# A change to a kernel

A Trainium2 kernel in raw Bass. Each change is traced through the code before it is run; then its result is given, and at the end why.

## The inputs

From the reference program:

~~~python
kernel_name = 'mk_seq_postln_d1_jaxref_r8_ede411'
_drawn_inputs = setup_inputs
def setup_inputs(seed: int=0):
    np.random.seed(seed)
    _w = jnp.asarray
    def _L0_attn_setup():
        import jax, jax.numpy as jnp
        import numpy as np
        IN_FEATURES = 256
        HEAD_NUM = 64
        D = IN_FEATURES // HEAD_NUM
        SCALE = float(np.sqrt(D))
        key = jax.random.key(seed)
        ks = jax.random.split(key, 9)
        F = IN_FEATURES
        x = jax.random.normal(ks[0], (4, 128, F), dtype=jnp.float32)
        w = lambda k: jax.random.normal(k, (F, F), dtype=jnp.float32) * 0.02
        b = lambda k: jax.random.normal(k, (F,), dtype=jnp.float32) * 0.01
        return {'x': x, 'Wq': w(ks[1]), 'bq': b(ks[2]), 'Wk': w(ks[3]), 'bk': b(ks[4]), 'Wv': w(ks[5]), 'bv': b(ks[6]), 'Wo': w(ks[7]), 'bo': b(ks[8])}
    _L0_attn_in = _L0_attn_setup()
    def _L0_ffn_setup():
        import jax, jax.numpy as jnp
        import numpy as np
        GROUP_SIZE = 64
        def ternary_quant(w_fp32, g=GROUP_SIZE):
            w = w_fp32.astype(jnp.bfloat16)
            w_g = w.reshape(-1, g)
            scale = jnp.clip(jnp.mean(jnp.abs(w_g), axis=-1, keepdims=True), 1e-08, None)
            q = jnp.clip(jnp.round(w_g / scale), -1, 1)
            w_hat = (q * scale).reshape(w.shape)
            return w + jax.lax.stop_gradient(w_hat - w)
        def rms_norm(x):
            eps = jnp.finfo(x.dtype).eps.astype(jnp.float32)
            xf = x.astype(jnp.float32)
            inv = jax.lax.rsqrt(jnp.mean(xf * xf, axis=-1, keepdims=True) + eps)
            return (xf * inv).astype(x.dtype)
        key = jax.random.key(seed)
        k1, k2, k3 = jax.random.split(key, 3)
        B, S, D = (2, 256, 256)
        H = 4 * D
        x = jax.random.normal(k1, (B, S, D), dtype=jnp.float32).astype(jnp.bfloat16)
        w_gate_up = jax.random.normal(k2, (2 * H, D), dtype=jnp.float32) * 0.02
        w_proj = jax.random.normal(k3, (D, H), dtype=jnp.float32) * 0.02
        return {'x': x, 'w_gate_up': w_gate_up, 'w_proj': w_proj}
    _L0_ffn_in = _L0_ffn_setup()
    _d = {'L0_attn_x': _L0_attn_in['x'], 'L0_attn_Wq': _L0_attn_in['Wq'], 'L0_attn_bq': _L0_attn_in['bq'], 'L0_attn_Wk': _L0_attn_in['Wk'], 'L0_attn_bk': _L0_attn_in['bk'], 'L0_attn_Wv': _L0_attn_in['Wv'], 'L0_attn_bv': _L0_attn_in['bv'], 'L0_attn_Wo': _L0_attn_in['Wo'], 'L0_attn_bo': _L0_attn_in['bo'], 'L0_ffn_w_gate_up': _L0_ffn_in['w_gate_up'], 'L0_ffn_w_proj': _L0_ffn_in['w_proj']}
    _x0 = _d['L0_attn_x']
    _d['L0_attn_x'] = jax.random.normal(jax.random.fold_in(jax.random.key(seed), 1), (4, 256, 256), dtype=_x0.dtype)
    del _x0
    return _d
def setup_inputs(seed=0):
    import zlib
    import numpy as np
    out = dict(_drawn_inputs(seed))
    spreads = {}
    factors = {'L0_attn_Wq': 8.0,
     'L0_attn_bq': 8.0,
     'L0_attn_Wk': 8.0,
     'L0_attn_bk': 64.0,
     'L0_attn_Wv': 7.458,
     'L0_attn_bv': 8.0,
     'L0_attn_Wo': 6.632,
     'L0_attn_bo': 26.852}
    for name, (base, spread) in spreads.items():
        noise = np.random.default_rng([zlib.crc32(name.encode()), seed]).standard_normal(out[name].shape)
        drawn = base * np.exp(spread * noise) if base else spread * noise
        out[name] = jnp.asarray(drawn.astype(out[name].dtype))
    for name, factor in factors.items():
        out[name] = (out[name] * factor).astype(out[name].dtype)
    return out
~~~

## The kernel

This version passes the check below.

~~~python
from contextlib import ExitStack
import numpy as np
import concourse.bass as bass
from concourse import mybir
ALU = mybir.AluOpType
ACT = mybir.ActivationFunctionType
AX_X = mybir.AxisListType.X
F32 = mybir.dt.float32
F32R = mybir.dt.float32r
BF16 = mybir.dt.bfloat16
U16 = mybir.dt.uint16
P = 128
BANK = 512
LN_EPS = 1e-5
RMS_EPS = float(np.finfo(np.float32).eps)
SCALE_FLOOR = 1e-8
GROUP = 64
SIGN_BIT, MAGNITUDE_BITS, BF16_TWO = 0x8000, 0x7FFF, 0x4000
def post_norm_layer(nc: bass.Bass, x, xT, wq, bq, wk, bk, wv, bv, wo, bo, w_gu, w_proj, out):
    B, S, F = x.shape
    ROWS = B * S
    TILES = ROWS // P
    FK = F // P
    ST = S // P
    HEADS = 4
    HD = F // HEADS
    STEPS = B * HEADS
    GU_CHUNKS = w_gu.shape[1]
    PR_CHUNKS = w_proj.shape[1] * F // BANK
    CHUNKS = GU_CHUNKS + PR_CHUNKS
    H = GU_CHUNKS * BANK // FK // 2
    UNITS = H // S
    G = B * UNITS
    WARM_UP = 7
    SCORE_SCALE = 1.0 / float(np.sqrt(HEADS))
    with ExitStack() as ctx:
        def sb(name, shape, dt):
            return ctx.enter_context(nc.sbuf_tensor(name, shape, dt))
        def sem(name):
            return ctx.enter_context(nc.semaphore(name))
        x_T = sb("x_T", [P, FK, ROWS], F32)
        x_rows = sb("x_rows", [P, TILES, F], F32)
        wq_s, wk_s, wv_s, wo_s = (sb(n, [P, FK, F], F32) for n in ("wq_s", "wk_s", "wv_s", "wo_s"))
        bq_s, bk_s = (sb(n, [P, FK], F32) for n in ("bq_s", "bk_s"))
        bq_half = sb("bq_half", [P, FK], F32)
        bv_s = sb("bv_s", [P, 2, F], F32)
        bo_s = sb("bo_s", [P, 2, F], F32)
        q_T = sb("q_T", [P, FK, ROWS], F32)
        k_T = sb("k_T", [P, FK, ROWS], F32)
        v_rows = sb("v_rows", [P, TILES, F], F32)
        probs = sb("probs", [P, 4, ST, S], F32)
        probs_T = sb("probs_T", [P, 4, ST, S], F32)
        feats_T = sb("feats_T", [P, 2, FK, S], F32)
        x1_pre = sb("x1_pre", [P, ST, F], F32)
        x1_rows = sb("x1_rows", [P, TILES, F], F32)
        x1T_hi = sb("x1T_hi", [P, FK, ROWS], F32R)
        x1T_lo = sb("x1T_lo", [P, FK, ROWS], F32R)
        neg_max = sb("neg_max", [P, STEPS, ST], F32)
        row_sum = sb("row_sum", [P, STEPS, ST], F32)
        inv_sum = sb("inv_sum", [P, STEPS, ST], F32)
        w_raw = sb("w_raw", [P, GU_CHUNKS, BANK], F32)
        w_bf = sb("w_bf", [P, CHUNKS, BANK], BF16)
        w_abs = sb("w_abs", [P, CHUNKS, BANK], BF16)
        w_half = sb("w_half", [P, CHUNKS, BANK], BF16)
        s_half = sb("s_half", [P, 2, 2, BANK], BF16)
        w_tern = sb("w_tern", [P, 4, 2, BANK], BF16)
        w_fin = sb("w_fin", [P, CHUNKS, BANK], F32R)
        table_load = sb("table_load", [P, 1], F32)
        ident = sb("ident", [P, P], F32)
        group_mean = sb("group_mean", [P, P], BF16)
        ones = sb("ones", [P, 1], F32)
        half_pow = sb("half_pow", [P, 2], F32)
        ln1_stats = sb("ln1_stats", [P, TILES, 6], F32)
        ln1_mv = sb("ln1_mv", [P, TILES, 2], F32)
        ln1_ve = sb("ln1_ve", [P, TILES], F32)
        ln1_rstd = sb("ln1_rstd", [P, TILES], F32)
        h = q_T[:, 0, :].rearrange("p (a n) -> p a n", a=2)
        h_square = w_raw[:, 0:UNITS, :]
        square_sum = w_raw[:, UNITS, :]
        square_fold = w_raw[:, UNITS + 1, 0:S]
        hT_hi = sb("hT_hi", [P, 2, BANK], F32R)
        hT_lo = sb("hT_lo", [P, 2, BANK], F32R)
        rms_ve = sb("rms_ve", [P, TILES], F32)
        rms_inv = sb("rms_inv", [P, TILES], F32)
        z = k_T[:, 0, :].rearrange("p (a t n) -> p a t n", a=2, t=ST)
        ln2_stats = sb("ln2_stats", [P, TILES, 6], F32)
        ln2_mv = sb("ln2_mv", [P, TILES, 2], F32)
        ln2_ve = sb("ln2_ve", [P, TILES], F32)
        ln2_rstd = sb("ln2_rstd", [P, TILES], F32)
        out_rows = x_rows
        bank = [ctx.enter_context(nc.psum_tensor(f"bank{i}", [P, BANK], F32)) for i in range(8)]
        proj_bank = bank[0:2]
        score_bank = bank[2:4]
        trans_bank = bank[4:6]
        feat_bank = bank[6]
        attn_bank = bank[7]
        y_bank = [bank[4:6], bank[6:8]]
        out_bank = [attn_bank] * (B - 1) + [feat_bank]
        in_xT = [sem("in_xT0"), sem("in_xT1")]
        in_xT_rest = sem("in_xT_rest")
        in_wq = [sem("in_wq0"), sem("in_wq1")]
        in_wk, in_wv, in_wo = sem("in_wk"), sem("in_wv"), sem("in_wo")
        in_bias = sem("in_bias")
        in_bv, in_bo, in_x = sem("in_bv"), sem("in_bo"), sem("in_x")
        in_w = [sem(f"in_w{i}") for i in range(3)]
        consts = sem("consts")
        table_loaded = sem("table_loaded")
        mean_ready = sem("mean_ready")
        bq_ready = sem("bq_ready")
        xbo_ready = sem("xbo_ready")
        proj_ready = sem("proj_ready")
        qk_ready = sem("qk_ready")
        v_ready = sem("v_ready")
        scores_ready = sem("scores_ready")
        max_ready = sem("max_ready")
        exp_done = sem("exp_done")
        inv_ready = sem("inv_ready")
        norm_done = sem("norm_done")
        pt_ready = sem("pt_ready")
        pt_taken = sem("pt_taken")
        pv_done = sem("pv_done")
        feats_ready = sem("feats_ready")
        attn_ready = sem("attn_ready")
        x1_pre_ready = sem("x1_pre_ready")
        ln1_seq = sem("ln1_seq")
        ln1_pow = sem("ln1_pow")
        x1_ready = sem("x1_ready")
        x1T_ready = sem("x1T_ready")
        x1T_hi_ready = sem("x1T_hi_ready")
        x1T_lo_ready = sem("x1T_lo_ready")
        wb_ready = sem("wb_ready")
        bits_ready = sem("bits_ready")
        scale_read = sem("scale_read")
        scale_ready = sem("scale_ready")
        mask_ready = sem("mask_ready")
        tern_ready = sem("tern_ready")
        ste_seq = sem("ste_seq")
        w_final = sem("w_final")
        gate_ready = sem("gate_ready")
        up_ready = sem("up_ready")
        silu_done = sem("silu_done")
        h_ready = sem("h_ready")
        hi_ready = sem("hi_ready")
        lo_ready = sem("lo_ready")
        sq_ready = sem("sq_ready")
        sum_seq = sem("sum_seq")
        ss_ready = sem("ss_ready")
        down_done = sem("down_done")
        rms_seq = sem("rms_seq")
        rms_pow = sem("rms_pow")
        z_ready = sem("z_ready")
        ln2_seq = sem("ln2_seq")
        ln2_pow = sem("ln2_pow")
        out_ready = sem("out_ready")
        stored = sem("stored")
        PAIRS = CHUNKS // 2
        plan = {-1: [("q", 0, 0), ("k", 0, 0), ("q", 0, 1)], 0: [("k", 0, 1)], 1: [("v", 0, 0)],
                4: [("v", 0, 1)], 5: [("q", 1, 0)], 6: [("k", 1, 0)], 8: [("q", 1, 1)], 9: [("k", 1, 1)],
                10: [("v", 1, 0)], 12: [("v", 1, 1)]}
        BF16_STEP = [0, 2, 4, 6, 8, 10]
        MEAN_STEP = [3, 5, 7, 9, 11, 13]
        for q, n in enumerate(MEAN_STEP):
            for u in range(2):
                plan[n + u] = plan.get(n + u, []) + [("scale", 2 * q + u, 0)]
        PV_STEP = [5, 7, 9, 11, 13, 15, 16, 17]
        FEATS_STEP = [8, 12, 16, 18]
        OUT_STEP = [9, 13, 18, 19]
        NORM1_STEP = [10, 15, 19, 20]
        X1T_STEP = [12, 17, 20, 21]
        uses, fill = [], {}
        for n in sorted(plan):
            fill[n] = range(len(uses), len(uses) + len(plan[n]))
            uses += plan[n]
        freed, counts = [], {"qk": 0, "v": 0, "scale": 0}
        for kind, _, _ in uses:
            which = "qk" if kind in "qk" else kind
            counts[which] += 1
            freed.append(({"qk": qk_ready, "v": v_ready, "scale": scale_read}[which], counts[which]))
        GU_BLOCKS = BANK // P
        def squares_read(g):
            return 4 * (g // UNITS) + max(1, g % UNITS)
        def use_of(kind, a, i):
            return uses.index((kind, a, i))
        def qk_value(kind, half, ct):
            return freed[use_of(kind, half, ct)][1]
        def sum_of_squares(b):
            return y_bank[b % 2][0][:, F:F + ST] if b < B - 1 else proj_bank[0][:, 0:ST]
        block = ctx.enter_context(nc.Block())
        @block.sync
        def _(sp):
            halfs = [slice(0, ROWS // 2), slice(ROWS // 2, ROWS)]
            for k in range(FK):
                sp.dma_start(x_T[:, k, halfs[0]], xT[:, k, halfs[0]]).then_inc(in_xT[k], 16)
            sp.dma_start(wk_s[:, :, :], wk.rearrange("(k p) n -> p k n", p=P)).then_inc(in_wk, 16)
            for i in range(2):
                sp.dma_start(bv_s[:, i, :], bv.partition_broadcast(P)).then_inc(in_bv, 16)
            sp.dma_start(w_raw[:, 0:4, :], w_gu[:, 0:4, :]).then_inc(in_w[0], 16)
            sp.dma_start(x_T[:, :, halfs[1]], xT[:, :, halfs[1]]).then_inc(in_xT_rest, 16)
            sp.dma_start(w_raw[:, 4:8, :], w_gu[:, 4:8, :]).then_inc(in_w[1], 16)
            sp.dma_start(wo_s[:, :, :], wo.rearrange("(k p) n -> p k n", p=P)).then_inc(in_wo, 16)
            sp.dma_start(x_rows[:, :, :], x.rearrange("b (t p) f -> p (b t) f", p=P)).then_inc(in_x, 16)
            for i in range(2):
                sp.dma_start(bo_s[:, i, :], bo.partition_broadcast(P)).then_inc(in_bo, 16)
            sp.wait_ge(wb_ready, 2)
            sp.dma_start(w_raw[:, 0:4, :].rearrange("p c n -> p (c n)"),
                         w_proj.rearrange("p k d -> p (k d)")).then_inc(in_w[2], 16)
            y_dram = out.rearrange("b (t p) f -> (b t) p f", p=P)
            for i in range(TILES):
                sp.wait_ge(out_ready, i + 1)
                sp.dma_start(y_dram[i], out_rows[:, i, :]).then_inc(stored, 16)
            sp.wait_ge(stored, 16 * TILES)
        @block.scalar
        def _(act):
            for k in range(FK):
                act.dma_start(wq_s[:, k, :], wq[k * P:(k + 1) * P, :]).then_inc(in_wq[k], 16)
            act.dma_start(bq_s[:, :], bq).then_inc(in_bias, 16)
            act.dma_start(bk_s[:, :], bk).then_inc(in_bias, 16)
            act.dma_start(wv_s[:, :, :], wv.rearrange("(k p) n -> p k n", p=P)).then_inc(in_wv, 16)
            def take_qk(p):
                kind, half, ct = uses[p]
                act.wait_ge(proj_ready, p + 1)
                cols = slice(half * BANK, half * BANK + BANK)
                if kind == "q":
                    act.activation(q_T[:, ct, cols], proj_bank[p % 2][:, :], ACT.Identity,
                                   bias=bq_half[:, ct:ct + 1], scale=SCORE_SCALE).then_inc(qk_ready, 1)
                else:
                    act.activation(k_T[:, ct, cols], proj_bank[p % 2][:, :], ACT.Identity,
                                   bias=bk_s[:, ct:ct + 1]).then_inc(qk_ready, 1)
            def exponentials(n):
                act.wait_ge(max_ready, n + 1)
                if n >= 4:
                    act.wait_ge(pt_ready, n - 3)
                for st in range(ST):
                    act.activation(probs[:, n % 4, st, :], score_bank[n % 2][:, st * S:(st + 1) * S],
                                   ACT.Exp, bias=neg_max[:, n, st:st + 1],
                                   accum_out=row_sum[:, n, st:st + 1]).then_inc(exp_done, 1)
            def take_pt(n):
                act.wait_ge(pt_ready, n + 1)
                if n >= 4:
                    act.wait_ge(pv_done, n // 2 - 1)
                act.copy(probs_T[:, n % 4, :, :].rearrange("p k s -> p (k s)"),
                         trans_bank[n % 2][:, :]).then_inc(pt_taken, 1)
            def take_feats(b):
                act.wait_ge(pv_done, 2 * b + 2)
                if b >= 2:
                    act.wait_ge(attn_ready, b - 1)
                act.copy(feats_T[:, b % 2, :, :].rearrange("p k s -> p (k s)"),
                         feat_bank[:, :]).then_inc(feats_ready, 1)
            def split_x1T(b):
                act.wait_ge(x1T_ready, b + 1)
                act.copy(x1T_hi[:, :, b * S:(b + 1) * S],
                         out_bank[b][:, :].rearrange("p (k s) -> p k s", k=FK)).then_inc(x1T_hi_ready, 1)
            def weights_bf16(q):
                act.wait_ge(in_w[q // 2], 16)
                c = 2 * q % GU_CHUNKS
                act.copy(w_bf[:, 2 * q:2 * q + 2, :], w_raw[:, c:c + 2, :]).then_inc(wb_ready, 1)
            def take_scale(p):
                c = uses[p][1]
                act.wait_ge(proj_ready, p + 1)
                if c >= 4:
                    act.wait_ge(tern_ready, c // 2 - 1)
                act.mul(s_half[:, c // 2 % 2, c % 2, :], proj_bank[p % 2][:, :], 0.5).then_inc(scale_read, 1)
            def silu(g):
                act.wait_ge(gate_ready, g + 1)
                if g >= 2:
                    act.wait_ge(lo_ready, g - 1)
                    act.wait_ge(sq_ready, g - 1)
                act.activation(h[:, g % 2, :], proj_bank[g % 2][:, :], ACT.Silu).then_inc(silu_done, 1)
            def round_h(g):
                act.wait_ge(h_ready, g + 1)
                if g >= 2:
                    act.wait_ge(down_done, ST * (g - 1))
                act.copy(hT_hi[:, g % 2, :], h[:, g % 2, :]).then_inc(hi_ready, 1)
            def squares(g):
                if g >= UNITS:
                    act.wait_ge(sum_seq, squares_read(g - UNITS))
                elif g == 0:
                    act.wait_ge(wb_ready, PAIRS)
                act.activation(h_square[:, g % UNITS, :], h[:, g % 2, :], ACT.Square).then_inc(sq_ready, 1)
            act.wait_ge(mean_ready, 2)
            act.activation(table_load[0:GROUP, :], group_mean[0:GROUP, 0:1], ACT.Exp).then_inc(table_loaded, 1)
            act.wait_ge(in_bias, 32)
            act.wait_ge(bq_ready, 1)
            for n in range(STEPS + G):
                g = n - STEPS
                for p in fill.get(n - 1, ()):
                    if uses[p][0] == "scale":
                        take_scale(p)
                    elif uses[p][0] in "qk":
                        take_qk(p)
                if 0 <= n - 3 < STEPS - 2:
                    take_pt(n - 3)
                if n in BF16_STEP:
                    weights_bf16(BF16_STEP.index(n))
                if n in FEATS_STEP:
                    take_feats(FEATS_STEP.index(n))
                if n - 1 in X1T_STEP and n - 1 < STEPS:
                    split_x1T(X1T_STEP.index(n - 1))
                if n < STEPS:
                    exponentials(n)
                if 0 <= g < G:
                    silu(g)
                if g == 0:
                    take_pt(STEPS - 2)
                    take_pt(STEPS - 1)
                if n in X1T_STEP and g >= 0:
                    split_x1T(X1T_STEP.index(n))
                if 0 <= g < G:
                    round_h(g)
                    squares(g)
        @block.vector
        def _(dve):
            dve.memset(group_mean[:, :], 0.0).then_inc(mean_ready, 1)
            dve.wait_ge(mean_ready, 1)
            for g in range(P // GROUP):
                part = slice(g * GROUP, (g + 1) * GROUP)
                dve.memset(group_mean[part, part], 1.0 / GROUP).then_inc(mean_ready, 1)
            dve.memset(w_tern[:, 0, 0, :], 0.0).then_inc(mean_ready, 1)
            dve.wait_ge(in_bias, 32)
            dve.tensor_scalar(bq_half[:, :], bq_s[:, :], SCORE_SCALE, None, ALU.mult).then_inc(bq_ready, 1)
            def take_v(p):
                _, half, i = uses[p]
                t = half * (TILES // 2) + 2 * i
                dve.wait_ge(proj_ready, p + 1)
                dve.wait_ge(in_bv, 32)
                dve.tensor_tensor(v_rows[:, t:t + 2, :].rearrange("p t n -> p (t n)"), proj_bank[p % 2][:, :],
                                  bv_s[:, :, :].rearrange("p t n -> p (t n)"), ALU.add).then_inc(v_ready, 1)
            def row_max(n):
                dve.wait_ge(scores_ready, n + 1)
                dve.tensor_reduce(neg_max[:, n, :], score_bank[n % 2][:, :].rearrange("p (t s) -> p t s", t=ST),
                                  AX_X, ALU.max, negate=True).then_inc(max_ready, 1)
            def normalise(n):
                dve.wait_ge(exp_done, 2 * n + 2)
                dve.reciprocal(inv_sum[:, n, :], row_sum[:, n, :]).then_inc(inv_ready, 1)
                dve.wait_ge(inv_ready, n + 1)
                for st in range(ST):
                    pr = probs[:, n % 4, st, :]
                    dve.tensor_scalar(pr, pr, inv_sum[:, n, st:st + 1], None, ALU.mult).then_inc(norm_done, 1)
            def weight_bits(q, part):
                cs = slice(2 * q, 2 * q + 2)
                wb = w_bf[:, cs, :]
                if part == 0:
                    dve.wait_ge(wb_ready, q + 1)
                    dve.tensor_scalar(w_abs[:, cs, :].bitcast(U16), wb.bitcast(U16), MAGNITUDE_BITS, None,
                                      ALU.bitwise_and).then_inc(bits_ready, 1)
                elif part == 1:
                    dve.wait_ge(bits_ready, 3 * q + 1)
                    dve.tensor_scalar(wb.bitcast(U16), wb.bitcast(U16), SIGN_BIT, BF16_TWO,
                                      ALU.bitwise_and, ALU.bitwise_or).then_inc(bits_ready, 1)
                    dve.tensor_scalar(w_half[:, cs, :], w_abs[:, cs, :], 0.5, None,
                                      ALU.mult).then_inc(bits_ready, 1)
            def ternary(q, part):
                cs = slice(2 * q, 2 * q + 2)
                sh, t = s_half[:, q % 2, :, :], w_tern[:, q % 4, :, :]
                if part == 0:
                    dve.wait_ge(scale_read, 2 * q + 2)
                    dve.tensor_scalar(sh, sh, SCALE_FLOOR_BF16 / 2, None, ALU.max).then_inc(scale_ready, 1)
                elif part == 1:
                    dve.wait_ge(scale_ready, q + 1)
                    if q >= 4:
                        dve.wait_ge(w_final, q - 3)
                    dve.tensor_tensor(t, w_abs[:, cs, :], sh, ALU.is_gt).then_inc(mask_ready, 1)
                else:
                    dve.wait_ge(mask_ready, q + 1)
                    dve.tensor_tensor(t, t, sh, ALU.mult).then_inc(tern_ready, 1)
            def norm1(b):
                ts = range(b * ST, (b + 1) * ST)
                dve.wait_ge(attn_ready, b + 1)
                dve.wait_ge(xbo_ready, b + 1)
                if b >= 1:
                    dve.wait_ge(x1_ready, ST * b)
                dve.tensor_tensor(x1_pre[:, :, :].rearrange("p t n -> p (t n)"), out_bank[b][:, :],
                                  x_rows[:, b * ST:(b + 1) * ST, :].rearrange("p t n -> p (t n)"),
                                  ALU.add).then_inc(x1_pre_ready, 1)
                dve.wait_ge(x1_pre_ready, b + 1)
                for st, t in enumerate(ts):
                    dve.bn_stats(ln1_stats[:, t, :], x1_pre[:, st, :]).then_inc(ln1_seq, 1)
                for st, t in enumerate(ts):
                    dve.wait_ge(ln1_seq, 5 * b + 1 + st)
                    dve.bn_aggr(ln1_mv[:, t, :], ln1_stats[:, t, :]).then_inc(ln1_seq, 1)
                dve.wait_ge(ln1_seq, 5 * b + 4)
                dve.tensor_scalar(ln1_ve[:, b * ST:(b + 1) * ST], ln1_mv[:, b * ST:(b + 1) * ST, 1],
                                  LN_EPS, None, ALU.add).then_inc(ln1_seq, 1)
            def norm1_apply(b):
                dve.wait_ge(ln1_pow, b + 1)
                for st in range(ST):
                    t = b * ST + st
                    dve.tensor_scalar(x1_rows[:, t, :], x1_pre[:, st, :], ln1_mv[:, t, 0:1],
                                      ln1_rstd[:, t:t + 1], ALU.subtract, ALU.mult).then_inc(x1_ready, 1)
            def split_x1T(b):
                dve.wait_ge(x1T_hi_ready, b + 1)
                dve.tensor_tensor(x1T_lo[:, :, b * S:(b + 1) * S],
                                  out_bank[b][:, :].rearrange("p (k s) -> p k s", k=FK),
                                  x1T_hi[:, :, b * S:(b + 1) * S].bitcast(F32),
                                  ALU.subtract).then_inc(x1T_lo_ready, 1)
            def gated(g):
                dve.wait_ge(silu_done, g + 1)
                dve.wait_ge(up_ready, g + 1)
                dve.tensor_tensor(h[:, g % 2, :], score_bank[g % 2][:, :], h[:, g % 2, :],
                                  ALU.mult).then_inc(h_ready, 1)
            def rest_of_h(g):
                dve.wait_ge(hi_ready, g + 1)
                if g >= 2:
                    dve.wait_ge(down_done, ST * (g - 1))
                dve.tensor_tensor(hT_lo[:, g % 2, :], h[:, g % 2, :], hT_hi[:, g % 2, :].bitcast(F32),
                                  ALU.subtract).then_inc(lo_ready, 1)
            def mean_square(b):
                dve.wait_ge(ss_ready, b + 1)
                dve.tensor_scalar(rms_ve[:, b * ST:(b + 1) * ST], sum_of_squares(b), 1.0 / H, RMS_EPS,
                                  ALU.mult, ALU.add).then_inc(rms_seq, 1)
            def add_ffn(b):
                dve.wait_ge(rms_pow, b + 1)
                if b >= 2:
                    dve.wait_ge(out_ready, ST * (b - 1))
                for st in range(ST):
                    t = b * ST + st
                    dve.wait_ge(down_done, ST * (UNITS * (b + 1) - 1) + st + 1)
                    dve.scalar_tensor_tensor(out=z[:, b % 2, st, :], in0=y_bank[b % 2][st][:, 0:F],
                                             scalar=rms_inv[:, t:t + 1], in1=x1_rows[:, t, :],
                                             op0=ALU.mult, op1=ALU.add).then_inc(z_ready, 1)
            def norm2(b):
                ts = range(b * ST, (b + 1) * ST)
                for st, t in enumerate(ts):
                    dve.wait_ge(z_ready, t + 1)
                    dve.bn_stats(ln2_stats[:, t, :], z[:, b % 2, st, :]).then_inc(ln2_seq, 1)
                for st, t in enumerate(ts):
                    dve.wait_ge(ln2_seq, 5 * b + 1 + st)
                    dve.bn_aggr(ln2_mv[:, t, :], ln2_stats[:, t, :]).then_inc(ln2_seq, 1)
                dve.wait_ge(ln2_seq, 5 * b + 4)
                dve.tensor_scalar(ln2_ve[:, b * ST:(b + 1) * ST], ln2_mv[:, b * ST:(b + 1) * ST, 1],
                                  LN_EPS, None, ALU.add).then_inc(ln2_seq, 1)
            def norm2_apply(b):
                dve.wait_ge(ln2_pow, b + 1)
                for st in range(ST):
                    t = b * ST + st
                    dve.tensor_scalar(out_rows[:, t, :], z[:, b % 2, st, :], ln2_mv[:, t, 0:1],
                                      ln2_rstd[:, t:t + 1], ALU.subtract, ALU.mult).then_inc(out_ready, 1)
            for n in range(STEPS + G + UNITS + 1):
                g = n - STEPS
                tern = [q for q in range(PAIRS) if n == MEAN_STEP[q] + 2]
                bits = [q for q in range(PAIRS) if n - 1 == BF16_STEP[q]]
                if n - 1 in X1T_STEP and n - 1 < STEPS:
                    split_x1T(X1T_STEP.index(n - 1))
                if n < STEPS:
                    row_max(n)
                if 1 <= n <= STEPS:
                    normalise(n - 1)
                if n in NORM1_STEP and g >= 0:
                    norm1(NORM1_STEP.index(n))
                if g == 0:
                    norm1_apply(1)
                if g >= UNITS + 2 and g % UNITS == 2:
                    mean_square(g // UNITS - 1)
                if g >= UNITS + 3 and g % UNITS == 3:
                    norm2(g // UNITS - 1)
                if g >= 2 * UNITS and g % UNITS == 0:
                    norm2_apply(g // UNITS - 2)
                if 0 <= g < G:
                    gated(g)
                for q in tern:
                    ternary(q, 0)
                for q in bits:
                    weight_bits(q, 0)
                for q in tern:
                    ternary(q, 1)
                for q in bits:
                    weight_bits(q, 1)
                for q in tern:
                    ternary(q, 2)
                for p in fill.get(n, ()):
                    if uses[p][0] == "v":
                        take_v(p)
                if n == X1T_STEP[0] - 1:
                    norm1_apply(0)
                if n in NORM1_STEP[0:2]:
                    norm1(NORM1_STEP.index(n))
                if n in X1T_STEP and g >= 0:
                    split_x1T(X1T_STEP.index(n))
                if n in NORM1_STEP and g >= 0:
                    norm1_apply(NORM1_STEP.index(n))
                if g >= UNITS + 2 and g % UNITS == 2:
                    add_ffn(g // UNITS - 1)
                if 0 <= g < G:
                    rest_of_h(g)
        @block.gpsimd
        def _(pool):
            pool.memset(ident[:, :], 0.0).then_inc(consts, 1)
            pool.memset(half_pow[:, :], -0.5).then_inc(consts, 1)
            pool.memset(ones[:, :], 1.0).then_inc(consts, 1)
            pool.wait_ge(consts, 3)
            pool.affine_select(out=ident[:, :], in_=ident[:, :], compare_op=ALU.not_equal, fill=1.0,
                               base=0, pattern=[[-1, P]], channel_multiplier=1).then_inc(consts, 1)
            def add_bo(b):
                xs = x_rows[:, b * ST:(b + 1) * ST, :]
                pool.tensor_tensor(xs, xs, bo_s[:, :, :], ALU.add).then_inc(xbo_ready, 1)
            def straight_through(q, part):
                cs = slice(2 * q, 2 * q + 2)
                t = w_tern[:, q % 4, :, :]
                if part == 0:
                    pool.wait_ge(tern_ready, q + 1)
                    pool.wait_ge(bits_ready, 3 * q + 3)
                    pool.tensor_tensor(t, t, w_half[:, cs, :], ALU.subtract).then_inc(ste_seq, 1)
                elif part == 1:
                    pool.wait_ge(ste_seq, 2 * q + 1)
                    pool.tensor_tensor(t, t, w_half[:, cs, :], ALU.add).then_inc(ste_seq, 1)
                else:
                    pool.wait_ge(ste_seq, 2 * q + 2)
                    pool.tensor_tensor(w_fin[:, cs, :], t, w_bf[:, cs, :], ALU.mult).then_inc(w_final, 1)
            def ln1_power(b):
                pool.wait_ge(ln1_seq, 5 * b + 5)
                pool.tensor_tensor(ln1_rstd[:, b * ST:(b + 1) * ST], ln1_ve[:, b * ST:(b + 1) * ST],
                                   half_pow[:, 0:ST], ALU.pow).then_inc(ln1_pow, 1)
            pool.wait_ge(in_x, 16)
            pool.wait_ge(in_bo, 32)
            add_bo(0)
            for q in range(PAIRS):
                straight_through(q, 0)
                straight_through(q, 1)
                if q == 2:
                    ln1_power(0)
                straight_through(q, 2)
                if q == 4:
                    ln1_power(1)
                if q + 1 < B:
                    add_bo(q + 1)
            def sum_squares(b, u):
                pool.wait_ge(sq_ready, UNITS * b + u + 1)
                if u == 1:
                    if b >= 1:
                        pool.wait_ge(sum_seq, 4 * b)
                    pool.tensor_tensor(square_sum[:, :], h_square[:, 0, :], h_square[:, 1, :],
                                       ALU.add).then_inc(sum_seq, 1)
                else:
                    pool.wait_ge(sum_seq, 4 * b + u - 1)
                    pool.tensor_tensor(square_sum[:, :], square_sum[:, :], h_square[:, u, :],
                                       ALU.add).then_inc(sum_seq, 1)
            def fold_squares(b, steps):
                pool.wait_ge(sum_seq, 4 * b + steps)
                if b >= 1:
                    pool.wait_ge(ss_ready, b)
                pool.tensor_tensor(square_fold[:, :], square_sum[:, 0:S], square_sum[:, S:2 * S],
                                   ALU.add).then_inc(sum_seq, 1)
            def rms_power(b):
                pool.wait_ge(rms_seq, b + 1)
                pool.tensor_tensor(rms_inv[:, b * ST:(b + 1) * ST], rms_ve[:, b * ST:(b + 1) * ST],
                                   half_pow[:, 0:ST], ALU.pow).then_inc(rms_pow, 1)
            def ln2_power(b):
                pool.wait_ge(ln2_seq, 5 * b + 5)
                pool.tensor_tensor(ln2_rstd[:, b * ST:(b + 1) * ST], ln2_ve[:, b * ST:(b + 1) * ST],
                                   half_pow[:, 0:ST], ALU.pow).then_inc(ln2_pow, 1)
            for b in range(B):
                if b >= 1:
                    rms_power(b - 1)
                sum_squares(b, 1)
                if b == 0:
                    ln1_power(2)
                sum_squares(b, 2)
                if b == 0:
                    ln1_power(3)
                if b >= 1:
                    ln2_power(b - 1)
                if b < B - 1:
                    sum_squares(b, 3)
                    fold_squares(b, 3)
                else:
                    fold_squares(b, 2)
            rms_power(B - 1)
            ln2_power(B - 1)
        @block.tensor
        def _(pe):
            def fill_bank(p):
                kind, a, i = uses[p]
                if p >= 2:
                    pe.wait_ge(*freed[p - 2])
                ps = proj_bank[p % 2]
                if kind == "scale":
                    pe.wait_ge(bits_ready, 3 * (a // 2) + 1)
                    last = pe.matmul(ps[:, :], group_mean[:, :], w_abs[:, a, :], start=True, stop=True)
                elif kind == "v":
                    for u in range(2):
                        t = a * (TILES // 2) + 2 * i + u
                        for k in range(FK):
                            last = pe.matmul(ps[:, u * F:(u + 1) * F], x_T[:, k, t * P:(t + 1) * P],
                                             wv_s[:, k, :], start=(k == 0), stop=(k == FK - 1))
                else:
                    w = wq_s if kind == "q" else wk_s
                    for k in range(FK):
                        if p == 0:
                            pe.wait_ge(in_xT[k], 16)
                            pe.wait_ge(in_wq[k], 16)
                        last = pe.matmul(ps[:, :], w[:, k, i * P:(i + 1) * P],
                                         x_T[:, k, a * BANK:(a + 1) * BANK], start=(k == 0), stop=(k == FK - 1))
                last.then_inc(proj_ready, 1)
            def scores(n):
                b, hd = n // HEADS, n % HEADS
                half, ct = b // 2, hd // 2
                part = slice(HD * (hd % 2), HD * (hd % 2) + HD)
                pe.wait_ge(qk_ready, qk_value("k", half, ct))
                if n >= 2:
                    pe.wait_ge(exp_done, 2 * (n - 1))
                for st in range(ST):
                    last = pe.matmul(score_bank[n % 2][:, st * S:(st + 1) * S],
                                     q_T[part, ct, b * S + st * P:b * S + (st + 1) * P],
                                     k_T[part, ct, b * S:(b + 1) * S], start=True, stop=True)
                last.then_inc(scores_ready, 1)
            def transposes(n):
                pe.wait_ge(norm_done, 2 * n + 2)
                if n >= 2:
                    pe.wait_ge(pt_taken, n - 1)
                for k in range(ST):
                    for st in range(ST):
                        last = pe.transpose(trans_bank[n % 2][:, k * S + st * P:k * S + (st + 1) * P],
                                            probs[:, n % 4, st, k * P:(k + 1) * P], ident[:, :])
                last.then_inc(pt_ready, 1)
            def weighted_values(m):
                b, ct = m // 2, m % 2
                pe.wait_ge(pt_taken, 2 * m + 2)
                pe.wait_ge(v_ready, b + 1)
                if ct == 0 and b >= 1:
                    pe.wait_ge(feats_ready, b)
                for k in range(ST):
                    for u in range(2):
                        col = (2 * ct + u) * HD
                        last = pe.matmul(feat_bank[u * HD:(u + 1) * HD, ct * S:(ct + 1) * S],
                                         v_rows[:, b * ST + k, col:col + HD], probs_T[:, (2 * m + u) % 4, k, :],
                                         start=(k == 0), stop=(k == ST - 1))
                last.then_inc(pv_done, 1)
            def attention_out(b):
                pe.wait_ge(feats_ready, b + 1)
                if b == 0:
                    pe.wait_ge(in_wo, 16)
                elif b < B - 1:
                    pe.wait_ge(x1T_lo_ready, b)
                for st in range(ST):
                    for k in range(FK):
                        last = pe.matmul(out_bank[b][:, st * F:(st + 1) * F],
                                         feats_T[:, b % 2, k, st * P:(st + 1) * P], wo_s[:, k, :],
                                         start=(k == 0), stop=(k == FK - 1))
                last.then_inc(attn_ready, 1)
            def transpose_x1(b):
                pe.wait_ge(x1_ready, ST * (b + 1))
                for k in range(FK):
                    for st in range(ST):
                        last = pe.transpose(out_bank[b][:, k * S + st * P:k * S + (st + 1) * P],
                                            x1_rows[:, b * ST + st, k * P:(k + 1) * P], ident[:, :])
                last.then_inc(x1T_ready, 1)
            def gate_up(g):
                b, u = g // UNITS, g % UNITS
                j = u * ST // GU_BLOCKS
                pe.wait_ge(x1T_lo_ready, b + 1)
                for gu, ps, ready in ((0, proj_bank[g % 2], gate_ready), (1, score_bank[g % 2], up_ready)):
                    if b == 0:
                        pe.wait_ge(w_final, 2 * j + gu + 1)
                    if g == 0 and gu == 0:
                        pe.wait_ge(scale_read, CHUNKS)
                    elif g == 0:
                        pe.wait_ge(exp_done, 2 * STEPS)
                    elif g >= 2:
                        pe.wait_ge(silu_done if gu == 0 else h_ready, g - 1)
                    for v in range(ST):
                        cols = slice((u * ST + v) % GU_BLOCKS * P, (u * ST + v) % GU_BLOCKS * P + P)
                        for k in range(FK):
                            for part in (x1T_lo, x1T_hi):
                                last = pe.matmul(ps[:, v * S:(v + 1) * S], w_fin[:, 4 * j + 2 * gu + k, cols],
                                                 part[:, k, b * S:(b + 1) * S],
                                                 start=(k == 0 and part is x1T_lo),
                                                 stop=(k == FK - 1 and part is x1T_hi))
                    last.then_inc(ready, 1)
            def down(g):
                b, u = g // UNITS, g % UNITS
                if b >= 2 and u == 0:
                    pe.wait_ge(z_ready, ST * (b - 1))
                elif g == 0:
                    pe.wait_ge(pt_taken, STEPS)
                elif g == UNITS:
                    pe.wait_ge(feats_ready, B)
                    pe.wait_ge(x1T_lo_ready, B)
                if b == 0:
                    pe.wait_ge(w_final, GU_CHUNKS // 2 + u // 2 + 1)
                pe.wait_ge(lo_ready, g + 1)
                for st in range(ST):
                    for v in range(ST):
                        for part in (hT_lo, hT_hi):
                            last = pe.matmul(y_bank[b % 2][st][:, 0:F],
                                             part[:, g % 2, v * S + st * P:v * S + (st + 1) * P],
                                             w_fin[:, GU_CHUNKS + u, v * F:(v + 1) * F],
                                             start=(u == 0 and v == 0 and part is hT_lo),
                                             stop=(u == UNITS - 1 and v == ST - 1 and part is hT_hi))
                    last.then_inc(down_done, 1)
            def row_squares(b):
                if b < B - 1:
                    pe.wait_ge(sum_seq, 4 * b + 4)
                    parts = [square_fold]
                else:
                    pe.wait_ge(sum_seq, 4 * b + 3)
                    pe.wait_ge(sq_ready, G)
                    parts = [square_fold] + [h_square[:, UNITS - 1, v * S:(v + 1) * S] for v in range(ST)]
                for st in range(ST):
                    for i, part in enumerate(parts):
                        last = pe.matmul(sum_of_squares(b)[:, st:st + 1], part[:, st * P:(st + 1) * P],
                                         ones[:, :], start=(i == 0), stop=(i == len(parts) - 1))
                last.then_inc(ss_ready, 1)
            pe.wait_ge(mean_ready, 2 + P // GROUP)
            for i in range(WARM_UP):
                pe.matmul(attn_bank[:, :], group_mean[:, :], w_tern[:, 0, 0, :], start=True, stop=True)
            for p in fill[-1]:
                if p == 1:
                    pe.wait_ge(in_wk, 16)
                fill_bank(p)
            for n in range(STEPS + G + 2):
                g = n - STEPS
                if n < STEPS:
                    scores(n)
                if 0 <= g < G:
                    gate_up(g)
                if n in PV_STEP and g < 0:
                    weighted_values(PV_STEP.index(n))
                for p in fill.get(n, ()):
                    if p == use_of("v", 0, 0):
                        pe.wait_ge(in_wv, 16)
                    if p == use_of("q", 1, 0):
                        pe.wait_ge(in_xT_rest, 16)
                    if p == use_of("scale", 0, 0):
                        pe.wait_ge(mean_ready, 1 + P // GROUP)
                    fill_bank(p)
                if n == 2:
                    pe.wait_ge(consts, 4)
                if 0 <= n - 2 < STEPS and n - 2 != STEPS - 1:
                    transposes(n - 2)
                if g == 0:
                    transposes(STEPS - 1)
                if n in PV_STEP and g >= 0:
                    weighted_values(PV_STEP.index(n))
                if n in OUT_STEP:
                    attention_out(OUT_STEP.index(n))
                if n in X1T_STEP:
                    transpose_x1(X1T_STEP.index(n))
                if g == G + 1:
                    row_squares(B - 1)
                if g >= 2:
                    down(g - 2)
                if UNITS < g < G and g % UNITS == 1:
                    row_squares(g // UNITS - 1)
def _bf16(value):
    bits = int(np.float32(value).view(np.uint32))
    bits = (bits + 0x7FFF + ((bits >> 16) & 1)) & 0xFFFF0000
    return float(np.uint32(bits).view(np.float32))
SCALE_FLOOR_BF16 = _bf16(SCALE_FLOOR)
def kernel(L0_attn_x, L0_attn_Wq, L0_attn_bq, L0_attn_Wk, L0_attn_bk, L0_attn_Wv, L0_attn_bv, L0_attn_Wo,
           L0_attn_bo, L0_ffn_w_gate_up, L0_ffn_w_proj):
    import numpy as _np
    import concourse.bacc as _bacc
    from concourse import mybir as _mybir
    from concourse.bass_utils import run_bass_kernel_spmd as _run
    x = _np.ascontiguousarray(L0_attn_x)
    B, S, F = x.shape
    xT = _np.ascontiguousarray(x.reshape(B * S, F // 128, 128).transpose(2, 1, 0))
    gu = _np.asarray(L0_ffn_w_gate_up)
    H = gu.shape[0] // 2
    gu = gu.reshape(2, H // 512, 512, F // 128, 128).transpose(4, 1, 0, 3, 2)
    gu = _np.ascontiguousarray(gu.reshape(128, -1, 512))
    pr = _np.ascontiguousarray(_np.asarray(L0_ffn_w_proj).reshape(F, H // 128, 128).transpose(2, 1, 0))
    bq, bk = (_np.asarray(a).reshape(F // 128, 128).T for a in (L0_attn_bq, L0_attn_bk))
    arrays = {"x": x, "xT": xT, "wq": L0_attn_Wq, "bq": bq, "wk": L0_attn_Wk, "bk": bk,
              "wv": L0_attn_Wv, "bv": L0_attn_bv, "wo": L0_attn_Wo, "bo": L0_attn_bo, "w_gu": gu, "w_proj": pr}
    arrays = {f"in_{n}_dram": _np.ascontiguousarray(a) for n, a in arrays.items()}
    nc = _bacc.Bacc("TRN2", target_bir_lowering=False, num_devices=1)
    args = [nc.dram_tensor(n, a.shape, _mybir.dt.from_np(a.dtype), kind="ExternalInput").ap()
            for n, a in arrays.items()]
    out = nc.dram_tensor("out_0_dram", (B, S, F), _mybir.dt.float32, kind="ExternalOutput").ap()
    post_norm_layer(nc, *args, out)
    r = _run(nc, [arrays], core_ids=[0])
    return r.results[0]["out_0_dram"]
~~~

## The check

Each version is built for the chip and then run in the instruction-level simulator with its race detector on. The run must end, and the outputs must be finite and agree with the reference within bounds. A version can fail by a data race, a semaphore race, a deadlock, NaN or inf, wrong values, a read of memory that it has not written, or a refusal by the build. The simulator fills memory that was never written with NaN and refuses most reads of bytes that still belong to an earlier tile.

## Change 1, to the kernel above

~~~diff
--- before.py
+++ after.py
@@ -163,9 +163,9 @@
             for u in range(2):
                 plan[n + u] = plan.get(n + u, []) + [("scale", 2 * q + u, 0)]
         PV_STEP = [5, 7, 9, 11, 13, 15, 16, 17]
-        FEATS_STEP = [8, 12, 16, 18]
+        FEATS_STEP = [8, 12, 17, 18]
         OUT_STEP = [9, 13, 18, 19]
-        NORM1_STEP = [10, 15, 19, 20]
+        NORM1_STEP = [10, 16, 19, 20]
         X1T_STEP = [12, 17, 20, 21]
         uses, fill = [], {}
         for n in sorted(plan):
@@ -294,10 +294,10 @@
                     weights_bf16(BF16_STEP.index(n))
                 if n in FEATS_STEP:
                     take_feats(FEATS_STEP.index(n))
-                if n - 1 in X1T_STEP and n - 1 < STEPS:
-                    split_x1T(X1T_STEP.index(n - 1))
                 if n < STEPS:
                     exponentials(n)
+                if n in X1T_STEP and g < 0:
+                    split_x1T(X1T_STEP.index(n))
                 if 0 <= g < G:
                     silu(g)
                 if g == 0:
@@ -439,16 +439,14 @@
                 g = n - STEPS
                 tern = [q for q in range(PAIRS) if n == MEAN_STEP[q] + 2]
                 bits = [q for q in range(PAIRS) if n - 1 == BF16_STEP[q]]
-                if n - 1 in X1T_STEP and n - 1 < STEPS:
-                    split_x1T(X1T_STEP.index(n - 1))
                 if n < STEPS:
                     row_max(n)
-                if 1 <= n <= STEPS:
+                if 1 <= n < STEPS:
                     normalise(n - 1)
+                if n == X1T_STEP[0] - 1:
+                    norm1_apply(0)
                 if n in NORM1_STEP and g >= 0:
                     norm1(NORM1_STEP.index(n))
-                if g == 0:
-                    norm1_apply(1)
                 if g >= UNITS + 2 and g % UNITS == 2:
                     mean_square(g // UNITS - 1)
                 if g >= UNITS + 3 and g % UNITS == 3:
@@ -463,6 +461,8 @@
                     weight_bits(q, 0)
                 for q in tern:
                     ternary(q, 1)
+                if n == STEPS - 1:
+                    normalise(n)
                 for q in bits:
                     weight_bits(q, 1)
                 for q in tern:
@@ -470,11 +470,9 @@
                 for p in fill.get(n, ()):
                     if uses[p][0] == "v":
                         take_v(p)
-                if n == X1T_STEP[0] - 1:
-                    norm1_apply(0)
-                if n in NORM1_STEP[0:2]:
+                if n in NORM1_STEP and g < 0:
                     norm1(NORM1_STEP.index(n))
-                if n in X1T_STEP and g >= 0:
+                if n in X1T_STEP:
                     split_x1T(X1T_STEP.index(n))
                 if n in NORM1_STEP and g >= 0:
                     norm1_apply(NORM1_STEP.index(n))
@@ -727,10 +725,10 @@
                     pe.wait_ge(consts, 4)
                 if 0 <= n - 2 < STEPS and n - 2 != STEPS - 1:
                     transposes(n - 2)
+                if n in PV_STEP and g >= 0:
+                    weighted_values(PV_STEP.index(n))
                 if g == 0:
                     transposes(STEPS - 1)
-                if n in PV_STEP and g >= 0:
-                    weighted_values(PV_STEP.index(n))
                 if n in OUT_STEP:
                     attention_out(OUT_STEP.index(n))
                 if n in X1T_STEP:
~~~

### Trace

1. The hunks, in order.
   - Constants: `FEATS_STEP[2]` goes from 16 to 17 and `NORM1_STEP[1]` from 15 to 16. This touches feat_bank, feats_T, feats_ready, x1_pre and ln1_seq.
   - Scalar: the early `split_x1T` moves from step n+1 to step n, after `exponentials(n)` (x1T_hi, attn_bank).
   - Vector, top: the delayed `split_x1T` goes, `normalise` is limited to `n < STEPS`, `norm1_apply(0)` moves up, and `norm1_apply(1)` at g == 0 goes.
   - Vector, middle: `normalise(15)` sits at n = 15 between ternary parts 1 and 2.
   - Vector, end: `norm1` runs there for g < 0, and `split_x1T` for every `n in X1T_STEP`.
   - Tensor: `weighted_values` for g >= 0 now precedes `transposes(STEPS - 1)`.

2. Sizes. B = 4, S = 256, F = 256, HEADS = 4, so STEPS = 16, ST = 2, FK = 2. `w_gu` has 8 chunks and w_proj adds 4, so CHUNKS = 12 and PAIRS = 6. H = 1024, UNITS = 4, G = 16. Hence g == 0 is n = 16.

3. Does every batch still get norm1, norm1_apply and both splits? On Vector, `norm1(0)` runs at n = 10 (g < 0) and `norm1_apply(0)` at n = 11. `norm1(1)` now runs at n = 16 under `n in NORM1_STEP and g >= 0`, and `norm1_apply(1)` comes from the same condition at the end of n = 16. Batches 2 and 3 follow at 19 and 20. `split_x1T` runs at 12, 17, 20 and 21 on both Scalar and Vector. Each runs exactly once, so the removed `norm1_apply(1)` is replaced.

4. Does the hoisted `norm1_apply(0)` at n = 11 stall? It waits `ln1_pow >= 1`. GpSimd reaches `ln1_power(0)` after `straight_through(2, 1)`, which needs tern_ready 3. That comes from `ternary(2, ...)` at n = MEAN_STEP[2] + 2 = 9. ln1_seq 5 comes from `norm1(0)` at n = 10. Both precede n = 11 on Vector, so the wait is met.

5. Does the earlier split of batch 0 at n = 12 form a cycle?
   - Scalar at n = 12 runs `take_scale` for chunk 8, `take_pt(9)`, `take_feats(1)`, `exponentials(12)` and then the split, which waits `x1T_ready >= 1`.
   - Tensor at n = 12 issues scores(12), the fills `("v",1,1)` and scale 9, transposes(10) and transpose_x1(0).
   - The v fill needs the bank of scale 7, taken by Scalar at n = 11. The scale 9 fill needs scale 8, taken at n = 12 ahead of the split. transposes(10) needs norm_done 22 (Vector n = 11) and pt_taken 9 (Scalar n = 11).
   - Vector's split waits `x1T_hi_ready >= 1` at the end of n = 12, after its `row_max(12)` and `take_v`.

   No edge points back, and `attention_out(1)` at n = 13 gets x1T_lo_ready 1.

6. Does `normalise(15)` at n = 15 stall? It waits `exp_done >= 32`. `exponentials(15)` needs max_ready 16, from `row_max(15)` at the head of the same Vector step, and pt_ready 12, from transposes(11) at Tensor n = 13. Scalar before it needs scale 11 (tern_ready 4, Vector n = 11) and `take_pt(12)` (pt_ready 13, pv_done 5). weighted_values(4) at n = 13 supplies pv_done 5. All are available. `inv_ready` still counts in order, since normalise(14) ran earlier in the step.

7. The later `norm1(1)` holds GpSimd at `if q == 4: ln1_power(1)`, which waits ln1_seq 10. `straight_through(5)` comes after that, giving w_final 6. That value is first needed by `down(2)` at n = 20. `norm1(1)` runs at Vector n = 16 before `gated(0)`, waiting on attn_ready 2 from Tensor n = 13. The delay is harmless by itself.

8. Now the constant `FEATS_STEP = [8, 12, 17, 18]` against the tensor reorder. Which consumers need the third `feats_ready`? `weighted_values(m)` has `if ct == 0 and b >= 1: pe.wait_ge(feats_ready, b)`. PV_STEP is [5, 7, 9, 11, 13, 15, 16, 17], so n = 16 gives m = 6, b = 3, ct = 0, and the wait is `feats_ready >= 3`. Only `take_feats` increments feats_ready, once per call. On Scalar the calls are at n = 8, 12, 17 and 18. So the count is 2 until Scalar enters n = 17.

9. Can Scalar finish n = 16 first? Its order there is `take_pt(13)`, `silu(0)`, then under `if g == 0:` `take_pt(14)` and `take_pt(15)`, then `round_h(0)` and `squares(0)`. `take_pt(15)` starts with `act.wait_ge(pt_ready, 16)`.
   - pt_ready is incremented once per `transposes(n)`, so 16 needs transposes(15).
   - The loop's general line excludes it (`n - 2 != STEPS - 1`), so its only issue is `if g == 0: transposes(STEPS - 1)`.

10. Where is that in Tensor's n = 16 after the change? The order is gate_up(0), transposes(14), weighted_values(6), transposes(15). The wait of weighted_values(6) for feats_ready 3 stands in front of transposes(15) in the Tensor stream. The Trainium skill's architecture overview gives each engine its own instruction stream and program counter, synchronised only through semaphores. A wait that is not met therefore holds later Tensor work. The permitted TensorE reorder is an LDWEIGHTS pull-ahead, and the Trainium skill's TensorE page keeps MATMULs in program order, so it cannot complete transposes(15) and post pt_ready.

11. The cycle, with values:
    - Tensor sits at feats_ready 2, needing 3.
    - Scalar sits in take_pt(15) at pt_ready 15, needing 16.
    - The increment Tensor needs is behind Scalar's wait, at n = 17.
    - The increment Scalar needs is behind Tensor's wait.

    Could another engine break it? Vector never increments feats_ready or pt_ready, and GpSimd and Sync do not either. In the version before the change, take_feats(2) was at Scalar n = 16 ahead of `take_pt(15)`, and transposes(15) was ahead of weighted_values(6). Both escapes are gone.

12. Do the engines really get this far? gate_up(0) needs x1T_lo_ready 1, w_final 1 and 2, scale_read 12 and exp_done 32, all met by the end of n = 15. transposes(14) needs norm_done 30 and pt_taken 13, from take_pt(12) at Scalar n = 15. take_pt(14) needs pt_ready 15 and pv_done 6, the latter from weighted_values(5) at n = 15. So both sides arrive at their blocking waits.

13. Other places: `take_feats(2)` at 17 would still precede `attention_out(2)` at 18, and the later splits are unchanged in step. No unordered access was found in the moved code before n = 16, since attn_bank reuse stays gated by x1_ready and x1T_lo_ready.

14. Weighing: the cycle between Tensor's `feats_ready >= 3` and Scalar's `pt_ready >= 16` holds on every schedule and comes before any output row is stored. The forecast is a deadlock at step 16.

Verdict before the run: it deadlocks (chance of passing: 2 in 100).

### Result

The version deadlocked.

~~~text
DeadlockException: Deadlock detected!
simulate(): machine quiescent with 24 timeline(s) still parked — deadlock:
  Core 0: ACT waits for PE, PE waits for ACT.
  Core 0: ACT is stuck at I-264 (EventSemaphore, just before kernel.py:241): pt_ready (Sem128) is 15 and must be >= 16. PE I-1318 (Matmult, kernel.py:610) would add 1, but comes 8 instructions after I-1309, where PE is stuck.
  Core 0: PE is stuck at I-1309 (Matmult, kernel.py:622): feats_ready (Sem131) is 2 and must be >= 3. ACT I-272 (TensorCopy, kernel.py:247) would add 1, but comes 5 instructions after I-264, where ACT is stuck; 1 more instruction would add to it.
  Core 0: DVE is stuck at I-649 (TensorTensor, kernel.py:405): hi_ready (Sem152) is 0 and must be >= 1. ACT I-267 (T
~~~

## Trying a fix

Steps 8 to 11 already found this fault. PE's stuck line is `weighted_values(6)`, with `feats_ready` 2 where 3 is needed. ACT's is `take_pt(15)`, with `pt_ready` 15 where 16 is needed. `take_feats(2)` must return ahead of that wait, which keeps the new Tensor order.

~~~diff
--- before.py
+++ after.py
@@ -164,5 +164,5 @@
                 plan[n + u] = plan.get(n + u, []) + [("scale", 2 * q + u, 0)]
         PV_STEP = [5, 7, 9, 11, 13, 15, 16, 17]
-        FEATS_STEP = [8, 12, 17, 18]
+        FEATS_STEP = [8, 12, 16, 18]
         OUT_STEP = [9, 13, 18, 19]
         NORM1_STEP = [10, 16, 19, 20]
~~~

At step 16 `take_feats(2)` needs `pv_done` 6 from `weighted_values(5)` at Tensor step 15 and `attn_ready` 1, both reachable. It gives `feats_ready` 3 before `take_pt(15)`, so `weighted_values(6)` and then `transposes(15)` can issue. `feats_T` reuse keeps its guard. The remaining risk is a hidden fault after step 16, but the later `norm1(1)`, its apply and the batch 1 split still find their counts in order. Chance of passing: 93 in 100.

The patched version passed the check.

The run confirms that the one constant cures the deadlock, and that no second fault shows in the simulator; the patched version was not run on a chip. It gives up the delay of `take_feats(2)` to step 17 and keeps the rest of the change. "`take_feats(2)` must return" holds only with the new Tensor order kept: issuing `transposes(STEPS - 1)` before `weighted_values(6)` again is another place to mend, not run.

## Why change 1 failed

An engine's stream does not pass an unmet wait. Before the change two orders each kept the cycle open: `take_feats(2)` ahead of `take_pt(15)`, and `transposes(15)` ahead of `weighted_values(6)`. A chip would hang as well (not run): the Trainium skill's page on debugging hangs lists unsatisfiable semaphore waits as a cause.

The trace in hindsight. Steps 8 to 11 decided it. Recounted against the code: the w_final 6 of step 7 is first needed by `down(2)` at n = 20, and step 12's scale_read 12, norm_done 30 and pv_done 6 hold. Step 12 leaves out that `weighted_values(6)` also waits pt_taken 14; `take_pt(13)` meets it before ACT blocks.

The patched version keeps the earlier split, the hoisted `norm1_apply(0)`, `normalise(15)` at n = 15 and `norm1(1)` at n = 16. Its pass settles the questions of steps 3 to 7 for the simulator.

To carry over. When a change delays a producer call on one engine, or moves its waiter ahead of other work on another engine, list each stream around that step. Check that no wait in front of the producer can be met only by work that comes after the waiter, directly or through a third engine.
